# A change to a kernel

A Trainium2 kernel in raw Bass. Each change is traced through the code before it is run; then its result is given, and at the end why.

## The inputs

From the reference program:

~~~python
kernel_name = 'mk_prb_d1_jaxref_r8_7db5b9'
~~~

The reference program's inputs, by name, type and shape:

~~~text
L0_attn_hidden_states: float32 [16, 256, 256]
L0_attn_w_dkv: float32 [128, 256]
L0_attn_w_q: float32 [256, 256]
L0_attn_w_uk: float32 [256, 128]
L0_attn_w_uv: float32 [256, 128]
L0_attn_w_o: float32 [256, 256]
L0_ffn_gate_w: float32 [16, 256]
L0_ffn_expert_gate_up: float32 [16, 352, 256]
L0_ffn_expert_down: float32 [16, 256, 176]
L0_ffn_shared_gate_up: float32 [1408, 256]
L0_ffn_shared_down: float32 [256, 704]
L0_ffn_shared_gate_vec: float32 [1, 256]
~~~

## The kernel

This version passes the check below. Parts that the changes do not touch are left out, as marked.

~~~python
from contextlib import ExitStack
import numpy as np
import concourse.bass as bass
from concourse import mybir
F32 = mybir.dt.float32
F16 = mybir.dt.float16
BF16 = mybir.dt.bfloat16
U32 = mybir.dt.uint32
I32 = mybir.dt.int32
ALU = mybir.AluOpType
ACT = mybir.ActivationFunctionType
AX_X = mybir.AxisListType.X
P = 128
B, S, H = 16, 256, 256
TOK = B * S
HEADS, HD, KV = 16, 16, 128
E, TOPK, I, SI = 16, 4, 176, 704
KC = H // P
GT = 512
NG = TOK // GT
TT = GT // P
BG = GT // S
NF = -(-SI // P)
TILES = TOK // P
SLOT_TILES = (TOK * TOPK + E * (P - 1)) // P
U = 4
SLOT_TILES = -(-SLOT_TILES // U) * U
NR = E + 1
EPS = 1e-5
NEWTON = 4
LN_STEPS = 4 + 3 * NEWTON
GU = 2 * I
EW = KC * GU + 2 * H
FW = 2 * KC * P + H
W_F = E * EW
W_Q = W_F + NF * FW
W_DKV = W_Q + KC * H
W_UKV = W_DKV + KC * KV
W_O = W_UKV + 2 * H
W_R = W_O + KC * H
RPAD = 32
W_ALL = W_R + KC * RPAD
CH = 2 * FW
SMALL = [(W_ALL - CH, CH), (W_Q, W_ALL - CH - W_Q)]
SHARED = [(c, CH) for c in range(W_F, W_Q, CH)]
assert NF % 2 == 0 and EW <= CH and len(SMALL) == 2 and E == 2 * NG
XS, WS = 16.0, 256.0
XW = XS * WS
QS = 4.0
SC = QS * QS * HD ** 0.5
PS = 1024.0
SLOPE = 0.0625
NEG = -(2.0 ** 100)
UNITS = 12
QT = S // P
BANK_S, BANK_T, BANK_O, BANK_X = (0, 1, 2), (3, 4), 5, (6, 7)
LAG_T, LAG_LO, LAG_V = 2, 3, 4
def unit(u):
    if u < 4:
        return 0, [2 * (4 * (u // 2) + j) + u % 2 for j in range(4)], 1
    u -= 4
    return 1, [2 * (2 * (u // 2) + j) + u % 2 for j in range(2)], 2
def lagged(n, s, lag):
    if isinstance(n, int) and (n * UNITS + s - lag < 0 or n * UNITS + s - lag >= B * UNITS):
        return None
    return (s - lag) % UNITS
def build(nc, x, wall, ident, mask, auxq, auxk, iota, tri, tids, jrow, out):
    x_v = x.rearrange("(g t p) h -> g p t h", p=P, t=TT)
    xb_v = x.rearrange("(n t p) h -> n p t h", p=P, t=QT)
    out_v = out.rearrange("(g t p) h -> g p t h", p=P, t=TT)
    xn_d = nc.dram_tensor("xn_d", (TOK, H), F32, kind="Internal").ap()
    xn_v = xn_d.rearrange("(g t p) h -> g p t h", p=P, t=TT)
    base_d = nc.dram_tensor("base_d", (B, P, QT * H), F32, kind="Internal").ap()
    ids_d = nc.dram_tensor("ids_d", (P * SLOT_TILES, 1), I32, kind="Internal").ap()
    y_d = nc.dram_tensor("y_d", (SLOT_TILES * P, H), F32, kind="Internal").ap()
    with ExitStack() as ctx:
        def sb(name, shape, dt=F32):
            return ctx.enter_context(nc.sbuf_tensor(name, shape, dt))
        def sem(name):
            return ctx.enter_context(nc.semaphore(name))
        bank = [ctx.enter_context(nc.psum_tensor(f"bank{i}", [P, 512], F32)) for i in range(8)]
        bank16 = [b[:, :].bitcast(F16) for b in bank]
        whi = sb("whi", [P, W_ALL], F16)
        wlo = sb("wlo", [P, W_ALL], F16)
        xhi = sb("xhi", [P, KC, TOK], F16)
        xlo = sb("xlo", [P, KC, TOK], F16)
        idf = sb("idf", [P, P])
        idh = sb("idh", [P, P], F16)
        idb = sb("idb", [P, P], BF16)
        maskb = sb("maskb", [P, P], BF16)
        trih = sb("trih", [P, P], F16)
        onesh = sb("onesh", [P, P], F16)
# ... lines 93 to 98 left out
        place = sb("place", [P, TILES * TOPK], I32)
        ids = sb("ids", [P, SLOT_TILES], I32)
        idp = sb("idp", [P, 2, TOPK + 1], I32)
        texp = sb("texp", [1, SLOT_TILES], I32)
        arena = sb("arena", [P, 17628])
        def view(at, shape, dt=F32):
            n = int(np.prod(shape))
            n32 = n if dt in (F32, I32, U32) else n // 2
            v = arena[:, at:at + n32]
            if dt != F32:
                v = v.bitcast(dt)
            names = "abcd"[:len(shape)]
            if len(shape) > 1:
                v = v.rearrange(f"p ({' '.join(names)}) -> p {' '.join(names)}", **dict(zip(names[1:], shape[1:])))
            return v, at + n32
        xin, a = view(0, [TT, H])
# ... lines 115 to 117 left out
        stage = [stage0, stage1]
# ... lines 119 to 129 left out
        eq, a = view(a, [TILES, E, TOPK], F16)
        msk, a = view(a, [TILES, E], F16)
        e4, a = view(a, [TILES, TOPK])
        tz, a = view(a, [TILES])
        s4, a = view(a, [TILES])
        r4, a = view(a, [TILES])
        cnt, a = view(a, [E], F16)
        nti, a = view(a, [E], I32)
        nth, a = view(a, [E], I32)
        scan0, a = view(a, [2 * E])
        scan1, a = view(a, [2 * E])
        slf, a = view(a, [TILES, E])
        prod, a = view(a, [TILES, E * TOPK])
        slk, a = view(a, [TILES * TOPK])
        pf, a = view(a, [TILES * TOPK])
        ti, a = view(a, [TILES * TOPK], I32)
        jr, a = view(a, [SLOT_TILES])
        ge, a = view(a, [SLOT_TILES, E])
        te, a = view(a, [SLOT_TILES])
        maskf, a = view(a, [P])
        trif, a = view(a, [P])
        xres, a = view(0, [QT, H])
        base, a = view(a, [QT, H])
        qT, a = view(a, [8, 2 * S], F16)
        kT, a = view(a, [8, 2 * S], F16)
# ... lines 155 to 162 left out
        prob, a = view(a, [3, 4, P])
        pthi, a = view(a, [4, 4 * P], F16)
        ptlo, a = view(a, [4, 4 * P], F16)
        onat, a = view(a, [2, QT, H])
        ohi, a = view(a, [KC, S], F16)
        olo, a = view(a, [KC, S], F16)
        xg, a = view(a, [U, H])
        idc, a = view(a, [U], I32)
        xgh, a = view(a, [2, KC * P], F16)
        xgl, a = view(a, [2, KC * P], F16)
        sg, a = view(a, [2, I])
        hx, a = view(a, [2, 2 * P])
        hth, a = view(a, [2, 2 * P], F16)
        htl, a = view(a, [2, 2 * P], F16)
        yb, a = view(a, [U, H])
        baser, a = view(0, [TT, H])
        yout, a = view(a, [TT, H])
        yg, a = view(a, [TT, TOPK, H])
# ... lines 181 to 186 left out
        const_in = sem("const_in")
        w_in = [sem(f"w_in{i}") for i in range(2)]
        whi_done = sem("whi_done")
        small_done = sem("small_done")
        wlo_done = sem("wlo_done")
        prep = sem("prep")
        zero_done = sem("zero_done")
        x_in = sem("x_in")
# ... lines 195 to 201 left out
        rt_ps = sem("rt_ps")
        lg_done = sem("lg_done")
        rt_step = sem("rt_step")
        top_done = sem("top_done")
        e4_done = sem("e4_done")
        pl_step = sem("pl_step")
        cnt_done = sem("cnt_done")
        pos_ps = sem("pos_ps")
        place_done = sem("place_done")
        copy_done = [sem(f"copy_done{i}") for i in range(2)]
        idc_done = sem("idc_done")
        idy_done = sem("idy_done")
        scat = [sem(f"scat{i}") for i in range(2)]
# ... lines 215 to 273 left out
        def cols(off, n, m):
            return whi[:, off + n * m:off + (n + 1) * m], wlo[:, off + n * m:off + (n + 1) * m]
        def link(eng, sem_, base_, ins, n):
            ins.then_inc(sem_, 1)
            eng.wait_ge(sem_, base_ + n)
        def attention(eng, step, extra, drain):
            def batch(n, half):
                for s in range(UNITS):
                    step(n, s, half, extra)
            for s in range(UNITS):
                extra(-1, s, 1)
            batch(0, 0)
            with eng.Fori(0, (B - 2) // 2) as i:
                batch(2 * i + 1, 1)
                batch(2 * i + 2, 0)
            batch(B - 1, 1)
            for s in range(drain):
                step(B, s, 0, lambda n, s, half: None)
            for s in range(UNITS):
                extra(B, s, 0)
        def expert_rounds(eng, steps):
            last = SLOT_TILES // U
            def take(i, u, k):
                n = i * U + u - k
                r = i if u >= k else i - 1
                if steps[k] is None or (isinstance(i, int) and not 0 <= n < SLOT_TILES):
                    return
                steps[k](*((n, (u - k) % U, r) if k == 3 else (n, (u - k) % U)))
# ... lines 302 to 311 left out
        @block.sync
        def _(sp):
            for s, n in ((xs_done, 16), (wlo_done, 2), (o_used, 1), (bs_done, 16),
                         (tx_ps, U), (xgl_done, 2), (h_done, 2), (htl_done, 2), (y_done[0], 1), (y_done[1], 1),
                         *((s, 16) for s in ys_done), (f_done, 2), (d_used, 4), (tok_done, 4), (out_done, 16)):
                sp.sem_inc(s, n)
            for dst, src in ((idf[:, :], ident), (maskf[:, :], mask), (iot[:, :], iota), (trif[:, :], tri),
                             (aux[:, 0], auxq), (aux[:, 1], auxk), (tid[:, :], tids), (jr[0:1, :], jrow)):
                sp.dma_start(dst, src).then_inc(const_in, 16)
            sp.dma_start(xin, x_v[0]).then_inc(x_in, 16)
            for n, (c, m) in enumerate(SMALL):
                sp.dma_start(stage[n][:, 0:m], wall[:, c:c + m]).then_inc(w_in[n], 16)
            sp.wait_ge(small_done, 2)
            def expert_weights(g):
                for u in range(2):
                    sp.wait_ge(wlo_done, 2 * g + u + 1)
                    sp.dma_start(stage[u][:, 0:EW], wall[:, bass.ds((2 * g + u) * EW, EW)]).then_inc(w_in[u], 16)
            with sp.Fori(0, NG - 1) as g:
                expert_weights(g)
                sp.wait_ge(xn_done, g * TT + TT)
                sp.dma_start(xin, x_v[g + 1]).then_inc(x_in, 16)
                sp.dma_start(xn_v[g], xn).then_inc(xs_done, 16)
            expert_weights(NG - 1)
            sp.wait_ge(xn_done, NG * TT)
            sp.dma_start(xn_v[NG - 1], xn).then_inc(xs_done, 16)
            for n, (c, m) in enumerate(SHARED):
                sp.wait_ge(wlo_done, n + 1 + E)
                sp.dma_start(stage[n % 2][:, 0:m], wall[:, c:c + m]).then_inc(w_in[n % 2], 16)
            sp.wait_ge(zero_done, 1)
            sp.dma_start(ids_d.rearrange("(p j) a -> p (j a)", p=P), ids[:, :]).then_inc(zero_done, 16)
            sp.wait_ge(xs_done, 16 * NG + 16)
            sp.wait_ge(place_done, 2)
            sp.dma_start(xres, xb_v[0]).then_inc(xres_in, 16)
            with sp.Fori(0, B - 1) as n:
                sp.wait_ge(base_done, n + 1)
                sp.dma_start(base_d[n].rearrange("p (t h) -> p t h", t=QT), base).then_inc(bs_done, 16)
                sp.dma_start(xres, xb_v[n + 1]).then_inc(xres_in, 16)
            sp.wait_ge(base_done, B)
            sp.dma_start(base_d[B - 1].rearrange("p (t h) -> p t h", t=QT), base).then_inc(bs_done, 16)
            sp.wait_ge(bs_done, 16 * B + 16)
            base_v = base_d.rearrange("(g b) p h -> g p b h", b=BG)
            baser_v = baser.rearrange("p (b t) h -> p b (t h)", b=BG)
            sp.dma_start(baser_v, base_v[0]).then_inc(base_in, 16)
            with sp.Fori(0, SLOT_TILES // U) as i:
                for u in range(U):
                    sp.wait_ge(y_done[u % 2], i * (U // 2) + u // 2 + 2)
                    sp.dma_start(y_d.rearrange("(j p) h -> j p h", p=P)[i * U + u], yb[:, u]).then_inc(ys_done[u], 16)
            with sp.Fori(0, NG - 1) as g:
                sp.wait_ge(d_used, g * TT + 8)
                sp.dma_start(baser_v, base_v[g + 1]).then_inc(base_in, 16)
                sp.wait_ge(tok_done, g * TT + 8)
                sp.dma_start(out_v[g], yout).then_inc(out_done, 16)
            sp.wait_ge(tok_done, NG * TT + 4)
            sp.dma_start(out_v[NG - 1], yout).then_inc(out_done, 16)
            sp.wait_ge(out_done, 16 * NG + 16)
        @block.gpsimd
        def _(pool):
            nc.gpsimd.memset(ids[:, :], 0).then_inc(zero_done, 1)
            def weights_lo(count, u, c, m):
                pool.wait_ge(whi_done, count)
                nc.gpsimd.tensor_tensor(wlo[:, c], stage[u][:, 0:m], whi[:, c], ALU.subtract).then_inc(wlo_done, 1)
            with pool.Fori(0, NG) as g:
                for u in range(2):
                    weights_lo(2 * g + u + 3, u, bass.ds((2 * g + u) * EW, EW), EW)
            for n, (c, m) in enumerate(SHARED):
                weights_lo(n + 3 + E, n % 2, slice(c, c + m), m)
            pool.wait_ge(place_done, 2)
            pool.wait_ge(zero_done, 17)
            def scatter(i):
                for u in range(2):
                    t = 2 * i + (u - 2)
                    if not isinstance(i, int):
                        pool.wait_ge(scat[u], i * 64 - 64)
                    nc.gpsimd.tensor_copy(idp[:, u, 0:TOPK], place[:, bass.ds(t * TOPK, TOPK)])
                    nc.gpsimd.tensor_copy(idp[:, u, TOPK:TOPK + 1], tid[:, bass.ds(t, 1)]).then_inc(copy_done[u], 1)
                    pool.wait_ge(zero_done, 17)
                    pool.wait_ge(copy_done[u], i)
                    for k in range(TOPK):
                        nc.gpsimd.indirect_dma_start(ids_d, bass.IndirectOffsetOnAxis(idp[:, u, k:k + 1], 0),
                                                     idp[:, u, TOPK:TOPK + 1], None).then_inc(scat[u], 16)
            scatter(1)
            with pool.Fori(2, TILES // 2 + 1) as i:
                scatter(i)
            for i in range(2):
                pool.wait_ge(scat[i], 64 * TILES // 2)
            nc.gpsimd.dma_start(ids[:, :], ids_d.rearrange("(p j) a -> p (j a)", p=P)).then_inc(ids_in, 16)
            pool.wait_ge(ids_in, 16)
            pool.wait_ge(xs_done, 16 * NG + 16)
            with pool.Fori(0, SLOT_TILES // U) as i:
                for u in range(U):
                    pool.wait_ge(tx_ps, i * U + u + 1)
                    nc.gpsimd.tensor_copy(idc[:, u:u + 1], ids[:, bass.ds(i * U + u, 1)]).then_inc(idc_done, 1)
                    pool.wait_ge(zero_done, 17)
                    pool.wait_ge(idc_done, i * U + u + 1)
                    nc.gpsimd.indirect_dma_start(xg[:, u], None, xn_d,
                                                 bass.IndirectOffsetOnAxis(idc[:, u:u + 1], 0)).then_inc(xg_in[u], 16)
            for u in range(U):
                pool.wait_ge(ys_done[u], 16 * SLOT_TILES // U + 16)
            with pool.Fori(0, NG) as g:
                for t in range(TT):
                    pool.wait_ge(tok_done, g * TT + t + 1)
                    nc.gpsimd.tensor_copy(idy[:, t], slot[:, bass.ds((g * TT + t) * TOPK, TOPK)]).then_inc(idy_done, 1)
                    pool.wait_ge(zero_done, 17)
                    pool.wait_ge(idy_done, g * TT + t + 1)
                    for k in range(TOPK):
                        nc.gpsimd.indirect_dma_start(yg[:, t, k], None, y_d,
                                                     bass.IndirectOffsetOnAxis(idy[:, t, k:k + 1], 0)).then_inc(yg_in[t], 16)
        @block.scalar
        def _(act):
            def weights_hi(count, u, c, m):
                act.wait_ge(w_in[u], count)
                nc.scalar.activation(whi[:, c], stage[u][:, 0:m], ACT.Copy, scale=WS)
                nc.scalar.activation(stage[u][:, 0:m], stage[u][:, 0:m], ACT.Copy, scale=WS).then_inc(whi_done, 1)
            for n, (c, m) in enumerate(SMALL):
                act.wait_ge(w_in[n], 16)
# ... lines 427 to 441 left out
            def exps(n, u):
                qt, heads, nk = unit(u)
                act.wait_ge(bias_done, n * UNITS + u + 1)
                sc = bank[BANK_S[u % 3]][:, :].rearrange("p (h k) -> p h k", k=nk * P)
                pr = prob[:, u % 3].rearrange("p b k -> p (b k)").rearrange("p (h k) -> p h k", k=nk * P)
                for j in range(len(heads)):
                    last = nc.scalar.activation(pr[:, j], sc[:, j], ACT.Exp, bias=nbias[:, u % 3, j:j + 1], scale=1.0 / SC)
                last.then_inc(exp_done, 1)
            def extra(n, s, half):
                m = n + 1
                here = not isinstance(n, int) or n < B - 1
                to = 1 - half
                if s == 0 and here:
                    act.wait_ge(c_ps, m + 1)
                    nc.scalar.activation(chi, bank[BANK_X[1]][:, 0:S], ACT.Copy, scale=XS / XW).then_inc(chi_done, 1)
                if s == 1 and here:
                    act.wait_ge(q_ps, m + 1)
                    src = bank[BANK_X[0]][:, :].rearrange("p (h a d) -> p h a d", a=1, d=HD)
                    nc.scalar.activation(qs.rearrange("p t h (a d) -> p (t h) a d", a=4)[:, :, 0:3:2],
                                         src.broadcast_to([P, QT * HEADS, 2, HD]), ACT.Copy,
                                         scale=QS / XW).then_inc(qhi_done, 1)
                if s in (3, 4) and here:
                    t = s - 3
                    x_ = bank[BANK_X[1 - t]]
                    act.wait_ge(kv_ps, m * QT + t + 1)
                    src = x_[:, 0:H].rearrange("p (h a d) -> p h a d", a=1, d=HD)
                    nc.scalar.activation(ks[:, t, :, 0:2 * HD].rearrange("p h (a d) -> p h a d", a=2),
                                         src.broadcast_to([P, HEADS, 2, HD]), ACT.Copy, scale=QS / XW)
                    nc.scalar.activation(vs[:, to * QT + t, :, 0:HD], x_[:, H:2 * H].rearrange("p (h d) -> p h d", d=HD),
                                         ACT.Copy, scale=XS / XW).then_inc(kvhi_done, 1)
                if s in (7, 9) and here:
                    t = (s - 7) // 2
                    act.wait_ge(qT_ps, m * QT + t + 1)
                    nc.scalar.copy(qT[:, :, to * S + t * P:to * S + (t + 1) * P],
                                   bank16[BANK_X[1]].rearrange("p (c q) -> p c q", c=8)).then_inc(qT_done, 1)
                if s == 5 and (not isinstance(n, int) or n > 0):
                    act.wait_ge(oT_ps, n)
                    nc.scalar.activation(ohi.rearrange("p c q -> p (c q)"), bank[BANK_X[1]][:, :],
                                         ACT.Copy).then_inc(ohi_done, 1)
            def step(n, s, half, extra):
                if s:
                    extra(n, s - 1, half)
                if lagged(n, s, LAG_T) is not None:
                    act.wait_ge(pt_ps, n * UNITS + s - LAG_T + 1)
                    nc.scalar.activation(pthi[:, (s - LAG_T) % 4], bank[BANK_T[(s - LAG_T) % 2]][:, :], ACT.Copy,
                                         scale=PS).then_inc(pthi_done, 1)
                if lagged(n, s, 0) is not None:
                    exps(n, s)
            attention(act, step, extra, LAG_T)
            def rows_hi(n, u):
                act.wait_ge(tx_ps, n + 1 + U)
                nc.scalar.activation(xgh[:, u % 2], bank[u % 2][:, 0:2 * P], ACT.Copy, scale=XS).then_inc(xgh_done, 1)
            def silu(n, u):
                act.wait_ge(gu_ps, n + 1)
                nc.scalar.activation(sg[:, u % 2], bank[2 + u % 2][:, 0:I], ACT.Silu, scale=1.0 / XW).then_inc(sg_done, 1)
            def inner_hi(n, u):
                act.wait_ge(th_ps, n + 1)
                nc.scalar.activation(hth[:, u % 2], bank[4 + u % 2][:, 0:2 * P], ACT.Copy).then_inc(hth_done, 1)
            def rows_out(n, u, rounds):
                if u % 2:
                    return
                act.wait_ge(y_ps, n + 1)
                act.wait_ge(ys_done[u], rounds * 16 + 16)
                nc.scalar.activation(yb[:, u], bank[6][:, 0:H], ACT.Copy, scale=1.0 / XW).then_inc(y_done[0], 1)
# ... lines 506 to 511 left out
                      .then_inc(silu_done, 1)
                    act.wait_ge(f_done, g * NF + f + 3)
                    nc.scalar.activation(hhi[:, f % 2], hf[:, f % 2], ACT.Copy).then_inc(fhi_done, 1)
        @block.vector
        def _(dve):
            V = nc.vector
            dve.wait_ge(const_in, 16 * 8)
            V.tensor_copy(idh[:, :], idf[:, :])
            V.tensor_copy(idb[:, :], idf[:, :])
            V.tensor_copy(maskb[:, :], maskf[:, :])
            V.tensor_copy(trih[:, :], trif[:, :])
            V.memset(onesh[:, :], 1.0)
            V.memset(scan0, 0.0)
            V.memset(scan1, 0.0).then_inc(prep, 1)
            V.memset(hx[:, :, I:2 * P], 0.0)
            for n, (c, m) in enumerate(SMALL):
                dve.wait_ge(whi_done, n + 1)
                V.scalar_tensor_tensor(wlo[:, c:c + m], stage[n][:, 0:m], WS, whi[:, c:c + m], ALU.mult, ALU.subtract)\
                 .then_inc(small_done, 1)
            def norm(g):
                dve.wait_ge(x_in, g * 16 + 16)
                for t in range(TT):
                    last = V.bn_stats(stats[:, t], xin[:, t])
                last.then_inc(stat_done, 1)
                dve.wait_ge(stat_done, g + 1)
                V.memset(nwt, 0.0)
                for t in range(TT):
                    last = V.bn_aggr(mv[:, t], stats[:, t])
                last.then_inc(ln_stat, 1)
                dve.wait_ge(ln_stat, g * LN_STEPS + 1)
                n = 1
                def step(ins):
                    nonlocal n
                    n += 1
                    link(dve, ln_stat, g * LN_STEPS, ins, n)
                step(V.tensor_scalar(var, mv[:, :, 1], EPS, None, ALU.add))
                step(V.tensor_scalar(rstd.bitcast(I32), var.bitcast(I32), 1, None, ALU.logical_shift_right))
                step(V.tensor_scalar(rstd.bitcast(I32), rstd.bitcast(I32), -1.0, float(0x5F3759DF), ALU.mult, ALU.add))
                for _ in range(NEWTON):
                    step(V.scalar_tensor_tensor(nwt, rstd, -0.5, rstd, ALU.mult, ALU.mult))
                    step(V.tensor_tensor(nwt, nwt, var, ALU.mult))
                    step(V.scalar_tensor_tensor(rstd, nwt, 1.5, rstd, ALU.add, ALU.mult))
                assert n == LN_STEPS
                dve.wait_ge(xs_done, g * 16 + 16)
                for t in range(TT):
                    V.tensor_scalar(xn[:, t], xin[:, t], mv[:, t, 0:1], rstd[:, t:t + 1],
                                    ALU.subtract, ALU.mult).then_inc(xn_done, 1)
            STEPS = 4
            def top(g):
                dve.wait_ge(rt_ps, g + 1)
                n = 0
                def step(ins):
                    nonlocal n
                    n += 1
                    link(dve, rt_step, g * STEPS, ins, n)
                V.tensor_copy(lg[:, :, 0:NR], bank[2][:, 0:TT * RPAD].rearrange("p (t e) -> p t e", t=TT)[:, :, 0:NR])\
                 .then_inc(lg_done, 1)
                dve.wait_ge(prep, 1)
                dve.wait_ge(lg_done, g + 1)
                for t in range(TT):
# ... lines 572 to 585 left out
                with nc.allow_low_precision("zeros and ones"):
                    V.tensor_reduce(msk[:, bass.ds(g * TT, TT)], eq[:, bass.ds(g * TT, TT)], AX_X, ALU.add)\
                     .then_inc(top_done, 1)
                assert n == STEPS
            def rows_turned_lo(g):
                for c in range(KC):
                    dve.wait_ge(xhi_done, g * KC + c + 1)
                    V.scalar_tensor_tensor(xlo[:, c, bass.ds(g * GT, GT)], bank[c][:, :], XS, xhi[:, c, bass.ds(g * GT, GT)],
                                           ALU.mult, ALU.subtract).then_inc(xlo_done, 1)
            norm(0)
            with dve.Fori(0, NG - 1) as g:
                rows_turned_lo(g)
                norm(g + 1)
                top(g)
            rows_turned_lo(NG - 1)
            top(NG - 1)
            done = 0
            def step(ins):
                nonlocal done
                done += 1
                link(dve, pl_step, 0, ins, done)
            dve.wait_ge(top_done, NG)
            with nc.allow_low_precision("counts up to 32"):
                V.tensor_reduce(cnt, msk.rearrange("p t e -> p e t"), AX_X, ALU.add).then_inc(cnt_done, 1)
            dve.wait_ge(e4_done, 1)
            step(V.tensor_reduce(s4, e4, AX_X, ALU.add))
            step(V.reciprocal(r4, s4))
            V.tensor_tensor(cw4[:, :, :], e4, r4.rearrange("p (t a) -> p t a", a=1).broadcast_to([P, TILES, TOPK]), ALU.mult)
            V.tensor_scalar(sgate[:, :], tz, 1.0, 0.5 / XW, ALU.add, ALU.mult)
            dve.wait_ge(pos_ps, 2)
            step(V.tensor_scalar(nti, bank[1][:, 0:E], float(P - 1), None, ALU.add))
            step(V.tensor_scalar(nth, nti, P.bit_length() - 1, None, ALU.logical_shift_right))
            a_, b_ = scan0, scan1
            step(V.tensor_copy(a_[:, E:2 * E], nth))
            for d in (1, 2, 4, 8):
                step(V.tensor_tensor(b_[:, E:2 * E], a_[:, E:2 * E], a_[:, E - d:2 * E - d], ALU.add))
                a_, b_ = b_, a_
            first = a_[:, E - 1:2 * E - 1]
            step(V.scalar_tensor_tensor(slf, first.rearrange("p (a e) -> p a e", a=1).broadcast_to([P, TILES, E]), float(P),
                                        bank[0][:, :].rearrange("p (t e) -> p t e", e=E), ALU.mult, ALU.add))
            step(V.tensor_tensor(prod.rearrange("p t (e k) -> p t e k", k=TOPK).rearrange("p t e k -> p (t e) k"),
                                 eq.rearrange("p t e k -> p (t e) k"),
                                 slf.rearrange("p t (e a) -> p (t e) a", a=1).broadcast_to([P, TILES * E, TOPK]), ALU.mult))
            step(V.tensor_reduce(slk.rearrange("p (t k) -> p t k", k=TOPK),
                                 prod.rearrange("p t (e k) -> p t k e", k=TOPK), AX_X, ALU.add))
            step(V.tensor_copy(slot[:, :], slk))
            step(V.tensor_scalar(ti, slot[:, :], P - 1, None, ALU.bitwise_and))
            step(V.tensor_copy(pf, ti))
            step(V.tensor_scalar(ti, slot[:, :], P.bit_length() - 1, None, ALU.logical_shift_right))
            step(V.tensor_copy(slk, ti))
            step(V.scalar_tensor_tensor(place[:, :], pf, float(SLOT_TILES), slk, ALU.mult, ALU.add))
            step(V.tensor_tensor(ge[0:1], jr[0:1, :].rearrange("p (j a) -> p j a", a=1).broadcast_to([1, SLOT_TILES, E]),
                                 first[0:1].rearrange("p (a e) -> p a e", a=1).broadcast_to([1, SLOT_TILES, E]), ALU.is_ge))
            step(V.tensor_reduce(te[0:1], ge[0:1], AX_X, ALU.add))
            V.tensor_scalar(texp[:, :], te[0:1], float(EW), float(-EW), ALU.mult, ALU.add).then_inc(place_done, 1)
            dve.wait_ge(place_done, 1)
            dve.wait_ge(xs_done, 16 * NG + 16)
            dve.wait_ge(wlo_done, 2 + E + len(SHARED))
            V.memset(vs[:, :, :, HD:HD + 1], 1.0)
            V.memset(qs[:, :, :, 48:64], 0.0)
            V.memset(ks[:, :, :, 48:64], 0.0).then_inc(place_done, 1)
            dve.wait_ge(place_done, 2)
            for t in range(QT):
                for n, buf in enumerate((qs, ks)):
                    last = V.tensor_copy(buf[:, t, :, 48:50], aux[:, n, t:t + 1, 0:2].broadcast_to([P, HEADS, 2]))
            last.then_inc(aux_done, 1)
            def tile_out(n, qt, half):
                dve.wait_ge(pv_ps, n * UNITS + (12 if qt else 4))
                o = bank[BANK_O][:, :].rearrange("p (h c) -> p h c", h=HEADS)
                V.reciprocal(rrec[:, qt].rearrange("p (h a) -> p h a", a=1), o[:, :, HD:HD + 1]).then_inc(rrec_done, 1)
                dve.wait_ge(rrec_done, n * QT + qt + 1)
                V.tensor_tensor(onat[:, half, qt].rearrange("p (h d) -> p h d", d=HD), o[:, :, 0:HD],
                                rrec[:, qt].rearrange("p (h a) -> p h a", a=1).broadcast_to([P, HEADS, HD]),
                                ALU.mult).then_inc(o_used, 1)
            def row_max(n, u):
                qt, heads, nk = unit(u)
                dve.wait_ge(s_ps, n * UNITS + u + 1)
                V.tensor_reduce(nmax[:, u % 3, 0:len(heads)],
                                bank[BANK_S[u % 3]][:, :].rearrange("p (h k) -> p h k", k=nk * P),
                                AX_X, ALU.max, negate=True).then_inc(max_done, 1)
            def bias(n, u):
                heads = unit(u)[1]
                dve.wait_ge(max_done, n * UNITS + u + 1)
                V.tensor_scalar(nbias[:, u % 3, 0:len(heads)], nmax[:, u % 3, 0:len(heads)], 1.0 / SC, None,
                                ALU.mult).then_inc(bias_done, 1)
            def extra(n, s, half):
                m = n + 1
                here = not isinstance(n, int) or n < B - 1
                before = not isinstance(n, int) or n > 0
                to = 1 - half
                if s == 0 and here:
                    dve.wait_ge(chi_done, m + 1)
                    V.scalar_tensor_tensor(clo, bank[BANK_X[1]][:, 0:S], XS / XW, chi, ALU.mult, ALU.subtract)\
                     .then_inc(clo_done, 1)
                if s == 1 and here:
                    dve.wait_ge(qhi_done, m + 1)
                    qv = qs.rearrange("p t h d -> p (t h) d")
                    V.scalar_tensor_tensor(qv[:, :, HD:2 * HD], bank[BANK_X[0]][:, :].rearrange("p (h d) -> p h d", d=HD),
                                           QS / XW, qv[:, :, 0:HD], ALU.mult, ALU.subtract).then_inc(qlo_done, 1)
                if s in (3, 4) and here:
                    t = s - 3
                    x_ = bank[BANK_X[1 - t]]
                    dve.wait_ge(kvhi_done, m * QT + t + 1)
                    V.scalar_tensor_tensor(ks[:, t, :, 2 * HD:3 * HD], x_[:, 0:H].rearrange("p (h d) -> p h d", d=HD),
                                           QS / XW, ks[:, t, :, 0:HD], ALU.mult, ALU.subtract)
                    v = vs[:, to * QT + t]
                    V.scalar_tensor_tensor(v[:, :, HD + 2:2 * HD + 2], x_[:, H:2 * H].rearrange("p (h d) -> p h d", d=HD),
                                           XS / XW, v[:, :, 0:HD], ALU.mult, ALU.subtract).then_inc(kvlo_done, 1)
                if s in (6, 10) and here:
                    t = (s - 6) // 4
                    dve.wait_ge(kT_ps, m * QT + t + 1)
                    V.tensor_copy(kT[:, :, to * S + t * P:to * S + (t + 1) * P],
                                  bank16[BANK_X[0]].rearrange("p (c q) -> p c q", c=8)).then_inc(kT_done, 1)
                if s == 5 and before:
                    dve.wait_ge(ohi_done, n)
                    V.scalar_tensor_tensor(olo.rearrange("p c q -> p (c q)"), bank[BANK_X[1]][:, :], 1.0,
                                           ohi.rearrange("p c q -> p (c q)"), ALU.mult, ALU.subtract).then_inc(olo_done, 1)
                if s == 8 and before:
                    dve.wait_ge(xres_in, n * 16)
                    dve.wait_ge(bs_done, n * 16)
                    dve.wait_ge(wo_ps, n)
                    V.scalar_tensor_tensor(base.rearrange("p t h -> p (t h)"), bank[BANK_X[0]][:, :], 1.0 / XW,
                                           xres.rearrange("p t h -> p (t h)"), ALU.mult, ALU.add).then_inc(base_done, 1)
            def step(n, s, half, extra):
                if lagged(n, s, 0) is not None:
                    row_max(n, s)
                if s in (7, 11):
                    extra(n, s - 1, half)
                if lagged(n, s, 0) is not None:
                    bias(n, s)
                if lagged(n, s, LAG_LO) is not None:
                    dve.wait_ge(pthi_done, n * UNITS + s - LAG_LO + 1)
                    V.scalar_tensor_tensor(ptlo[:, (s - LAG_LO) % 4], bank[BANK_T[(s - LAG_LO) % 2]][:, :], PS,
                                           pthi[:, (s - LAG_LO) % 4], ALU.mult, ALU.subtract).then_inc(ptlo_done, 1)
                v = lagged(n, s, LAG_V)
                if v == 3:
                    tile_out(n, 0, half)
                if v == 11:
                    tile_out(n - 1, 1, 1 - half)
                if s and s not in (7, 11):
                    extra(n, s - 1, half)
            attention(dve, step, extra, LAG_V)
            def rows_lo(n, u):
                dve.wait_ge(xgh_done, n + 1)
                V.scalar_tensor_tensor(xgl[:, u % 2], bank[u % 2][:, 0:2 * P], XS, xgh[:, u % 2], ALU.mult,
                                       ALU.subtract).then_inc(xgl_done, 1)
            def inner(n, u):
                dve.wait_ge(sg_done, n + 1)
                V.scalar_tensor_tensor(hx[:, u % 2, 0:I], bank[2 + u % 2][:, I:2 * I], XS / XW, sg[:, u % 2],
                                       ALU.mult, ALU.mult).then_inc(h_done, 1)
            def inner_lo(n, u):
                dve.wait_ge(hth_done, n + 1)
                V.scalar_tensor_tensor(htl[:, u % 2], bank[4 + u % 2][:, 0:2 * P], 1.0, hth[:, u % 2], ALU.mult,
                                       ALU.subtract).then_inc(htl_done, 1)
            def rows_out(n, u, rounds):
                if u % 2 == 0:
                    return
                dve.wait_ge(y_ps, n + 1)
                dve.wait_ge(ys_done[u], rounds * 16 + 16)
                V.tensor_scalar(yb[:, u], bank[7][:, 0:H], 1.0 / XW, None, ALU.mult).then_inc(y_done[1], 1)
            expert_rounds(dve, (rows_lo, inner, inner_lo, rows_out))
            def shared_inner(g, f):
                dve.wait_ge(silu_done, g * NF + f + 1)
                dve.wait_ge(u_ps, g * NF + f + 1)
                V.scalar_tensor_tensor(hf[:, f % 2], bank[2 * (f % 2) + 1][:, :], XS / XW, sgs[:, f % 2],
                                       ALU.mult, ALU.mult).then_inc(f_done, 1)
                dve.wait_ge(fhi_done, g * NF + f + 1)
                V.tensor_tensor(hlo[:, f % 2], hf[:, f % 2], hhi[:, f % 2], ALU.subtract).then_inc(flo_done, 1)
            def shared_out(g):
                dve.wait_ge(base_in, g * 16 + 16)
                dve.wait_ge(d_ps, g * NF + NF)
                for t in range(TT):
                    V.scalar_tensor_tensor(acc[:, t, 0], bank[4 + t // 2][:, (t % 2) * H:(t % 2 + 1) * H],
                                           sgate[:, bass.ds(g * TT + t, 1)], baser[:, t], ALU.mult,
                                           ALU.add).then_inc(d_used, 1)
# ... lines 761 to 785 left out
        def _(pe):
            mm = nc.tensor.matmul
            def three(dst, pairs, start=True, stop=True, **more):
                n = 0
                for (lh, ll), (rh, rl) in pairs:
                    for a, b in ((lh, rh), (lh, rl), (ll, rh)):
                        last = mm(dst, a, b, start=start and n == 0, stop=stop and n == 3 * len(pairs) - 1, **more)
                        n += 1
                return last
            pe.wait_ge(prep, 1)
            pe.wait_ge(small_done, 2)
            with pe.Fori(0, NG) as g:
                pe.wait_ge(xn_done, g * TT + TT)
# ... lines 799 to 803 left out
                pe.wait_ge(xlo_done, g * KC + KC)
                for t in range(TT):
                    ts = bass.ds(g * GT + t * P, P)
                    last = three(bank[2][:, t * RPAD:t * RPAD + NR],
                                 [((xhi[:, k, ts], xlo[:, k, ts]), [w[:, 0:NR] for w in cols(W_R, k, RPAD)]) for k in range(KC)])
                last.then_inc(rt_ps, 1)
            pe.wait_ge(top_done, NG)
            mskf = msk.rearrange("p t e -> p (t e)")
            for d in range(1, TILES):
                mm(bank[0][:, d * E:], onesh[:, :], mskf[:, 0:(TILES - d) * E], start=d == 1, stop=False,
                   skip_group_check=True)
            last = mm(bank[0][:, :], trih[:, :], mskf, start=False, stop=True, skip_group_check=True)
            last.then_inc(pos_ps, 1)
            pe.wait_ge(cnt_done, 1)
            mm(bank[1][:, 0:E], onesh[:, :], cnt, start=True, stop=True).then_inc(pos_ps, 1)
            pe.wait_ge(aux_done, 1)
            def scores(n, u, half):
                qt, heads, nk = unit(u)
                dst = bank[BANK_S[u % 3]][:, :].rearrange("p (h k) -> p h k", k=nk * P)
                if u == 0:
                    pe.wait_ge(qT_done, n * QT + QT)
                    pe.wait_ge(kT_done, n * QT + QT)
                if not isinstance(n, int) or n * UNITS + u >= 3:
                    pe.wait_ge(exp_done, n * UNITS + u - 2)
                b0 = half * S
                for j, h in enumerate(heads):
                    r = 64 * (h % 2)
                    last = mm(dst[:, j], qT[r:r + 64, h // 2, b0 + qt * P:b0 + (qt + 1) * P],
                              kT[r:r + 64, h // 2, b0:b0 + nk * P],
                              start=j == 0, stop=False, skip_group_check=True)
                last = mm(dst[:, :, (nk - 1) * P:nk * P], idb[:, :],
                          maskb[:, :].rearrange("p (a k) -> p a k", a=1).broadcast_to([P, len(heads), P]),
                          start=False, stop=True, skip_group_check=True)
                last.then_inc(s_ps, 1)
            def transpose_probs(n, s):
                m = s - LAG_T
                pe.wait_ge(exp_done, n * UNITS + m + 1)
                if not isinstance(n, int) or n * UNITS + m >= 2:
                    pe.wait_ge(ptlo_done, n * UNITS + m - 1)
                for i in range(4):
                    last = nc.tensor.transpose(bank[BANK_T[m % 2]][:, i * P:(i + 1) * P], prob[:, m % 3, i], idf[:, :])
                last.then_inc(pt_ps, 1)
# ... lines 846 to 921 left out
            def step(n, s, half, extra):
                if lagged(n, s, 0) is not None:
                    scores(n, s, half)
                if lagged(n, s, LAG_T) is not None:
                    transpose_probs(n, s)
                v = lagged(n, s, LAG_V)
                if v is not None:
                    values(n, s, v, half if s >= LAG_V else 1 - half)
                extra(n, s, half)
            attention(pe, step, extra, LAG_V)
            pe.wait_ge(wlo_done, 2 + E + len(SHARED))
            pe.wait_ge(base_done, B)
            offs = [pe.alloc_register(f"expert_columns{u}") for u in range(U)]
            def expert(n, u):
                pe.reg_load(offs[u], texp[0:1, bass.ds(n, 1)])
            def columns_of(u):
                return pe.snap(offs[u], min_val=0, max_val=(E - 1) * EW)
            def rows(n, u, rounds):
                pe.wait_ge(xg_in[u], rounds * 16 + 16)
                pe.wait_ge(xgl_done, n + 1)
                for c in range(KC):
                    last = nc.tensor.transpose(bank[u % 2][:, c * P:(c + 1) * P], xg[:, u, c * P:(c + 1) * P], idf[:, :])
                last.then_inc(tx_ps, 1)
            def gate_up(n, u):
                off = columns_of(u)
                pe.wait_ge(xgl_done, n + 3)
                pe.wait_ge(h_done, n + 1)
                three(bank[2 + u % 2][:, 0:GU],
                      [((xgh[:, u % 2, c * P:(c + 1) * P], xgl[:, u % 2, c * P:(c + 1) * P]),
                        [w[:, bass.ds(off + c * GU, GU)] for w in (whi, wlo)]) for c in range(KC)]).then_inc(gu_ps, 1)
            def turn(n, u):
                pe.wait_ge(h_done, n + 3)
                pe.wait_ge(htl_done, n + 1)
                for c in range(2):
                    last = nc.tensor.transpose(bank[4 + u % 2][:, c * P:(c + 1) * P], hx[:, u % 2, c * P:(c + 1) * P], idf[:, :])
                last.then_inc(th_ps, 1)
            def down(n, u, rounds):
                off = columns_of(u)
                pe.wait_ge(htl_done, n + 3)
                pe.wait_ge(y_done[u % 2], rounds * 2 + u // 2 + 1)
                three(bank[6 + u % 2][:, 0:H],
                      [((hth[:, u % 2, c * P:(c + 1) * P], htl[:, u % 2, c * P:(c + 1) * P]),
                        [w[:, bass.ds(off + KC * GU + c * H, H)] for w in (whi, wlo)]) for c in range(2)]).then_inc(y_ps, 1)
            last_round = SLOT_TILES // U
            def take(i, u):
                for k, stepk in enumerate((rows, gate_up, turn, down)):
                    n = i * U + u - k
                    if k == 2 and not (isinstance(i, int) and i * U + u >= SLOT_TILES):
                        expert(i * U + u, u)
                    if isinstance(i, int) and not 0 <= n < SLOT_TILES:
                        continue
                    r = i if u >= k else i - 1
                    if k in (0, 3):
                        stepk(n, (u - k) % U, r)
                    else:
                        stepk(n, (u - k) % U)
# ... lines 978 to 1020 left out
    def chunked(w, n):
        return w.T.reshape(-1, P, n).transpose(1, 0, 2).reshape(P, -1)
# ... lines 1023 to 1030 left out
def constants():
# ... lines 1032 to 1039 left out
    iota = np.tile(np.arange(E, dtype=f32), (P, 1))
# ... lines 1041 to 1044 left out
def kernel(**inputs):
# ... lines 1046 to 1057 left out
    args = [nc.dram_tensor(f"in_{n}", v.shape, mybir.dt.from_np(v.dtype), kind="ExternalInput").ap()
            for n, v in arrays.items()]
    out = nc.dram_tensor("out", (TOK, H), F32, kind="ExternalOutput").ap()
# ... lines 1061 to 1064 left out
~~~

## The check

Each version is built for the chip and then run in the instruction-level simulator with its race detector on. The run must end, and the outputs must be finite and agree with the reference within bounds. A version can fail by a data race, a semaphore race, a deadlock, NaN or inf, wrong values, a read of memory that it has not written, or a refusal by the build. The simulator fills memory that was never written with NaN and refuses most reads of bytes that still belong to an earlier tile. The race detector takes semaphore waits and drains, with what follows from them, as order. Queue order serves between TensorE's matmuls and transposes, except in the row-tile case below; on another engine it does not order a compute instruction's write after an earlier compute instruction's read, whatever the distance. It also counts as data races, when nothing orders them, two engines on one PSUM bank and 32-partition quadrant, reads included; two matmuls from different row tiles of one tiling mode into one bank and quadrant; and two Pool instructions in which different Q7 cores both read or both write the same 16 partitions, the cores being counted from each operand's start partition. A wait on an engine's compute instruction covers its earlier compute instructions. Most reads of SBUF or PSUM bytes last written under another tensor's name are refused, padding included.

## Change 1, to the kernel above

~~~diff
--- before.py
+++ after.py
@@ -23,6 +23,7 @@
 NF = -(-SI // P)
 TILES = TOK // P
 SLOT_TILES = (TOK * TOPK + E * (P - 1)) // P
+PRE = 1
 U = 4
 SLOT_TILES = -(-SLOT_TILES // U) * U
 NR = E + 1
@@ -133,7 +134,7 @@
         tz, a = view(a, [TILES])
         s4, a = view(a, [TILES])
         r4, a = view(a, [TILES])
-        cnt, a = view(a, [E], F16)
+        pre, a = view(a, [2, (TILES + 1) * E], F16)
         nti, a = view(a, [E], I32)
         nth, a = view(a, [E], I32)
         scan0, a = view(a, [2 * E])
@@ -143,9 +144,6 @@
         slk, a = view(a, [TILES * TOPK])
         pf, a = view(a, [TILES * TOPK])
         ti, a = view(a, [TILES * TOPK], I32)
-        jr, a = view(a, [SLOT_TILES])
-        ge, a = view(a, [SLOT_TILES, E])
-        te, a = view(a, [SLOT_TILES])
         maskf, a = view(a, [P])
         trif, a = view(a, [P])
         xres, a = view(0, [QT, H])
@@ -166,12 +164,15 @@
         onat, a = view(a, [2, QT, H])
         ohi, a = view(a, [KC, S], F16)
         olo, a = view(a, [KC, S], F16)
+        hx, a = view(a, [2, 2 * P])
+        firsts, b = view(a, [E])
+        jr, b = view(b, [SLOT_TILES])
+        ge, b = view(b, [SLOT_TILES, E])
         xg, a = view(a, [U, H])
         idc, a = view(a, [U], I32)
         xgh, a = view(a, [2, KC * P], F16)
         xgl, a = view(a, [2, KC * P], F16)
         sg, a = view(a, [2, I])
-        hx, a = view(a, [2, 2 * P])
         hth, a = view(a, [2, 2 * P], F16)
         htl, a = view(a, [2, 2 * P], F16)
         yb, a = view(a, [U, H])
@@ -205,7 +206,8 @@
         top_done = sem("top_done")
         e4_done = sem("e4_done")
         pl_step = sem("pl_step")
-        cnt_done = sem("cnt_done")
+        pre_done = sem("pre_done")
+        te_step = sem("te_step")
         pos_ps = sem("pos_ps")
         place_done = sem("place_done")
         copy_done = [sem(f"copy_done{i}") for i in range(2)]
@@ -315,10 +317,10 @@
                          (tx_ps, U), (xgl_done, 2), (h_done, 2), (htl_done, 2), (y_done[0], 1), (y_done[1], 1),
                          *((s, 16) for s in ys_done), (f_done, 2), (d_used, 4), (tok_done, 4), (out_done, 16)):
                 sp.sem_inc(s, n)
+            sp.dma_start(xin, x_v[0]).then_inc(x_in, 16)
             for dst, src in ((idf[:, :], ident), (maskf[:, :], mask), (iot[:, :], iota), (trif[:, :], tri),
                              (aux[:, 0], auxq), (aux[:, 1], auxk), (tid[:, :], tids), (jr[0:1, :], jrow)):
                 sp.dma_start(dst, src).then_inc(const_in, 16)
-            sp.dma_start(xin, x_v[0]).then_inc(x_in, 16)
             for n, (c, m) in enumerate(SMALL):
                 sp.dma_start(stage[n][:, 0:m], wall[:, c:c + m]).then_inc(w_in[n], 16)
             sp.wait_ge(small_done, 2)
@@ -392,6 +394,15 @@
             scatter(1)
             with pool.Fori(2, TILES // 2 + 1) as i:
                 scatter(i)
+            width = E
+            while width > 1:
+                width //= 2
+                pool.wait_ge(te_step, E.bit_length() - width.bit_length())
+                nc.gpsimd.tensor_tensor(ge[0:1, :, 0:width], ge[0:1, :, 0:width], ge[0:1, :, width:2 * width],
+                                        ALU.add).then_inc(te_step, 1)
+            pool.wait_ge(te_step, E.bit_length())
+            nc.gpsimd.tensor_scalar(texp[:, :], ge[0:1, :, 0], float(EW), float(-EW), ALU.mult, ALU.add).then_inc(te_step, 1)
+            pool.wait_ge(te_step, E.bit_length() + 1)
             for i in range(2):
                 pool.wait_ge(scat[i], 64 * TILES // 2)
             nc.gpsimd.dma_start(ids[:, :], ids_d.rearrange("(p j) a -> p (j a)", p=P)).then_inc(ids_in, 16)
@@ -515,19 +526,6 @@
         @block.vector
         def _(dve):
             V = nc.vector
-            dve.wait_ge(const_in, 16 * 8)
-            V.tensor_copy(idh[:, :], idf[:, :])
-            V.tensor_copy(idb[:, :], idf[:, :])
-            V.tensor_copy(maskb[:, :], maskf[:, :])
-            V.tensor_copy(trih[:, :], trif[:, :])
-            V.memset(onesh[:, :], 1.0)
-            V.memset(scan0, 0.0)
-            V.memset(scan1, 0.0).then_inc(prep, 1)
-            V.memset(hx[:, :, I:2 * P], 0.0)
-            for n, (c, m) in enumerate(SMALL):
-                dve.wait_ge(whi_done, n + 1)
-                V.scalar_tensor_tensor(wlo[:, c:c + m], stage[n][:, 0:m], WS, whi[:, c:c + m], ALU.mult, ALU.subtract)\
-                 .then_inc(small_done, 1)
             def norm(g):
                 dve.wait_ge(x_in, g * 16 + 16)
                 for t in range(TT):
@@ -593,6 +591,20 @@
                     V.scalar_tensor_tensor(xlo[:, c, bass.ds(g * GT, GT)], bank[c][:, :], XS, xhi[:, c, bass.ds(g * GT, GT)],
                                            ALU.mult, ALU.subtract).then_inc(xlo_done, 1)
             norm(0)
+            dve.wait_ge(const_in, 16 * 8)
+            V.tensor_copy(idh[:, :], idf[:, :])
+            V.tensor_copy(idb[:, :], idf[:, :])
+            V.tensor_copy(maskb[:, :], maskf[:, :])
+            V.tensor_copy(trih[:, :], trif[:, :])
+            V.memset(onesh[:, :], 1.0)
+            V.memset(scan0, 0.0)
+            V.memset(pre, 0.0)
+            V.memset(scan1, 0.0).then_inc(prep, 1)
+            V.memset(hx[:, :, I:2 * P], 0.0)
+            for n, (c, m) in enumerate(SMALL):
+                dve.wait_ge(whi_done, n + 1)
+                V.scalar_tensor_tensor(wlo[:, c:c + m], stage[n][:, 0:m], WS, whi[:, c:c + m], ALU.mult, ALU.subtract)\
+                 .then_inc(small_done, 1)
             with dve.Fori(0, NG - 1) as g:
                 rows_turned_lo(g)
                 norm(g + 1)
@@ -605,14 +617,25 @@
                 done += 1
                 link(dve, pl_step, 0, ins, done)
             dve.wait_ge(top_done, NG)
+            mskf = msk.rearrange("p t e -> p (t e)")
+            src = 0
             with nc.allow_low_precision("counts up to 32"):
-                V.tensor_reduce(cnt, msk.rearrange("p t e -> p e t"), AX_X, ALU.add).then_inc(cnt_done, 1)
+                step(V.tensor_copy(pre[:, 0, E:], mskf))
+                for d in (1, 2, 4, 8, 16):
+                    n = d * E
+                    V.tensor_copy(pre[:, 1 - src, 0:n + E], pre[:, src, 0:n + E])
+                    ins = V.tensor_tensor(pre[:, 1 - src, n + E:], pre[:, src, n + E:], pre[:, src, E:-n], ALU.add)
+                    src = 1 - src
+                    if d < TILES // 2:
+                        step(ins)
+                ins.then_inc(pre_done, 1)
+            assert src == PRE
             dve.wait_ge(e4_done, 1)
             step(V.tensor_reduce(s4, e4, AX_X, ALU.add))
             step(V.reciprocal(r4, s4))
             V.tensor_tensor(cw4[:, :, :], e4, r4.rearrange("p (t a) -> p t a", a=1).broadcast_to([P, TILES, TOPK]), ALU.mult)
             V.tensor_scalar(sgate[:, :], tz, 1.0, 0.5 / XW, ALU.add, ALU.mult)
-            dve.wait_ge(pos_ps, 2)
+            dve.wait_ge(pos_ps, 1)
             step(V.tensor_scalar(nti, bank[1][:, 0:E], float(P - 1), None, ALU.add))
             step(V.tensor_scalar(nth, nti, P.bit_length() - 1, None, ALU.logical_shift_right))
             a_, b_ = scan0, scan1
@@ -621,6 +644,7 @@
                 step(V.tensor_tensor(b_[:, E:2 * E], a_[:, E:2 * E], a_[:, E - d:2 * E - d], ALU.add))
                 a_, b_ = b_, a_
             first = a_[:, E - 1:2 * E - 1]
+            V.tensor_copy(firsts[0:1], first[0:1])
             step(V.scalar_tensor_tensor(slf, first.rearrange("p (a e) -> p a e", a=1).broadcast_to([P, TILES, E]), float(P),
                                         bank[0][:, :].rearrange("p (t e) -> p t e", e=E), ALU.mult, ALU.add))
             step(V.tensor_tensor(prod.rearrange("p t (e k) -> p t e k", k=TOPK).rearrange("p t e k -> p (t e) k"),
@@ -633,11 +657,7 @@
             step(V.tensor_copy(pf, ti))
             step(V.tensor_scalar(ti, slot[:, :], P.bit_length() - 1, None, ALU.logical_shift_right))
             step(V.tensor_copy(slk, ti))
-            step(V.scalar_tensor_tensor(place[:, :], pf, float(SLOT_TILES), slk, ALU.mult, ALU.add))
-            step(V.tensor_tensor(ge[0:1], jr[0:1, :].rearrange("p (j a) -> p j a", a=1).broadcast_to([1, SLOT_TILES, E]),
-                                 first[0:1].rearrange("p (a e) -> p a e", a=1).broadcast_to([1, SLOT_TILES, E]), ALU.is_ge))
-            step(V.tensor_reduce(te[0:1], ge[0:1], AX_X, ALU.add))
-            V.tensor_scalar(texp[:, :], te[0:1], float(EW), float(-EW), ALU.mult, ALU.add).then_inc(place_done, 1)
+            V.scalar_tensor_tensor(place[:, :], pf, float(SLOT_TILES), slk, ALU.mult, ALU.add).then_inc(place_done, 1)
             dve.wait_ge(place_done, 1)
             dve.wait_ge(xs_done, 16 * NG + 16)
             dve.wait_ge(wlo_done, 2 + E + len(SHARED))
@@ -724,6 +744,9 @@
                     tile_out(n - 1, 1, 1 - half)
                 if s and s not in (7, 11):
                     extra(n, s - 1, half)
+            V.tensor_tensor(ge[0:1], jr[0:1, :].rearrange("p (j a) -> p j a", a=1).broadcast_to([1, SLOT_TILES, E]),
+                            firsts[0:1].rearrange("p (a e) -> p a e", a=1).broadcast_to([1, SLOT_TILES, E]),
+                            ALU.is_ge).then_inc(te_step, 1)
             attention(dve, step, extra, LAG_V)
             def rows_lo(n, u):
                 dve.wait_ge(xgh_done, n + 1)
@@ -807,15 +830,10 @@
                     last = three(bank[2][:, t * RPAD:t * RPAD + NR],
                                  [((xhi[:, k, ts], xlo[:, k, ts]), [w[:, 0:NR] for w in cols(W_R, k, RPAD)]) for k in range(KC)])
                 last.then_inc(rt_ps, 1)
-            pe.wait_ge(top_done, NG)
-            mskf = msk.rearrange("p t e -> p (t e)")
-            for d in range(1, TILES):
-                mm(bank[0][:, d * E:], onesh[:, :], mskf[:, 0:(TILES - d) * E], start=d == 1, stop=False,
-                   skip_group_check=True)
-            last = mm(bank[0][:, :], trih[:, :], mskf, start=False, stop=True, skip_group_check=True)
-            last.then_inc(pos_ps, 1)
-            pe.wait_ge(cnt_done, 1)
-            mm(bank[1][:, 0:E], onesh[:, :], cnt, start=True, stop=True).then_inc(pos_ps, 1)
+            pe.wait_ge(pre_done, 1)
+            mm(bank[0][:, :], onesh[:, :], pre[:, PRE, 0:TILES * E], start=True, stop=False)
+            mm(bank[0][:, :], trih[:, :], msk.rearrange("p t e -> p (t e)"), start=False, stop=True)
+            mm(bank[1][:, 0:E], onesh[:, :], pre[:, PRE, TILES * E:], start=True, stop=True).then_inc(pos_ps, 1)
             pe.wait_ge(aux_done, 1)
             def scores(n, u, half):
                 qt, heads, nk = unit(u)
@@ -931,6 +949,7 @@
             attention(pe, step, extra, LAG_V)
             pe.wait_ge(wlo_done, 2 + E + len(SHARED))
             pe.wait_ge(base_done, B)
+            pe.wait_ge(te_step, E.bit_length() + 1)
             offs = [pe.alloc_register(f"expert_columns{u}") for u in range(U)]
             def expert(n, u):
                 pe.reg_load(offs[u], texp[0:1, bass.ds(n, 1)])
~~~

### Trace

1. The diff, in order.
- `PRE = 1` is added; `cnt` gives way to `pre`, F16, [2, 33·16].
- `jr`, `ge`, `te` leave the routing area. `hx` moves ahead of `xg`; `firsts`, `jr`, `ge` are laid from the offset where `xg` begins.
- `cnt_done` gives way to `pre_done`, `te_step`.
- SP issues the `xin` load before the constants.
- Pool gains a halving sum over `ge` and the write of `texp`.
- DVE: setup moves behind `norm(0)` and gains `V.memset(pre, 0.0)`; a prefix sum fills `pre`; the `pos_ps` wait drops to 1; `firsts` is copied; `place_done` moves to the write of `place`; the `is_ge` moves to just before `attention`.
- PE: three matmuls into banks 0 and 1 replace 33; a wait on `te_step` is added.

2. Layout. `firsts`, `jr`, `ge` take 16 + 144 + 2304 = 2464 words. From the same start, `xg` takes 1024, `idc` 4, `xgh` and `xgl` 256 each, `sg` 352, `hth` and `htl` 256 each: 2404 words, so `ge` also covers 60 words of `yb`. The end of that chain is unchanged, since `hx` only changes place. The routing area gains 528 − 8 words and loses 2592, so it shrinks. All views belong to the one tensor `arena`. The `stage` views lie in lines left out, so their overlap with `jr` or `hx` cannot be computed.

3. Who overwrites the `ge` region? Pool's gathers into `xg` and its copy into `idc` follow `pool.wait_ge(te_step, E.bit_length() + 1)`, value 6, which covers the `texp` instruction and, through the chain, DVE's read of `jr` and `firsts`. The writers of `xgh`, `sg`, `hth`, `yb` follow PE's expert matmuls and transposes, and PE now waits for `te_step` 6. The reuse is ordered.

4. Setup behind `norm(0)`. `norm(0)` waits on `x_in` 16 and `xs_done` 16, the latter given by SP's `sem_inc` at the start; neither needs `small_done`. SP's `wait_ge(small_done, 2)` is met after the setup, as `whi_done` comes from ACT. PE waits on `prep` and `small_done` before its loop. No cycle forms. `const_in` still counts eight DMAs. `V.memset(pre, 0.0)` precedes the memset that raises `prep`, and `top` holds `dve.wait_ge(prep, 1)`, so it is complete before `pre` is used.

5. Prefix sum, values. Block 0 (16 columns) stays zero; blocks 1 to 32 get `mskf`. For d = 1, n = 16: columns 0:32 are copied; 32:528 receive src[32:528] + src[16:512], 496 each. For d = 16, n = 256: 0:272 are copied; 272:528 receive src[272:528] + src[16:272], 256 each. After five rounds block j holds tiles 0 to j−1 summed. `src` runs 1, 0, 1, 0, 1, which equals `PRE`. Counts up to 32 are exact in F16.

6. Prefix sum, order. Rounds d = 1, 2, 4, 8 end in `step`, which waits on the add and so covers the copy before it. Each round's copy and add write disjoint columns of the other half; the half overwritten was last read in the round before, which was waited on. Round 16 skips `step` and raises `pre_done` only, so `pl_step` stays in count with `done`. PE's wait on `pre_done` covers the copy and the writes of `msk` behind `top_done`.

7. PE. Bank 0 gets ones × blocks 0 to 31 (512 columns, one bank) with `start=True`, then `trih` × `msk` adds: the same sum as the 32 matmuls removed. Bank 1 gets block 32, the totals. The single increment sits on the last matmul; the Trainium skill, "PSUM — Partial Sum Buffer", states that matmuls complete in program order, so `pos_ps` 1 covers both banks. The removed wait on `top_done` is implied by `pre_done`.

8. `firsts` and `place_done`. The copy reads `first` after the last scan `step`; the next `step` covers its write. `place_done` reaches 1 on `place`, DVE waits for it, then the memsets raise it to 2. The `is_ge` reads only `jr` and `firsts` and writes `ge`, behind the waits on `wlo_done` and `xs_done`. `is_ge` on F32 was already run on DVE.

9. Pool's tree, counts. `E.bit_length()` is 5. Width 8 waits for 5 − 4 = 1 (DVE's increment), width 4 for 2, width 2 for 3, width 1 for 4; the four adds raise the value to 5; `texp` waits for 5 and raises 6. Each wait can be met by one increment only. DVE reaches `is_ge` after `place_done` 2 without needing Pool beyond `wlo_done`, so no deadlock arises. All operands lie on partition 0 in SBUF, served by core 0. `texp` is I32 written from F32 exact integers up to 15 × 1216; the Trainium skill does not say whether Pool refuses that conversion, and a small risk of refusal remains.

10. Pool's tree, neighbours. Inside `scatter` and the gather loops each `tensor_copy(...).then_inc(...)` is followed by `pool.wait_ge(zero_done, 17)`, already met, and only then by the wait on the copy's own semaphore. DVE's `top` shows the same form with `prep`. These look like spacers, placed where loop-dependent values occur. The new waits are on constants in straight code, as in the use of `link` on `pl_step`, where increment and wait on one semaphore are adjacent with one instruction each. The first add follows the end of the `Fori` and its wait on `te_step` 1; the last scatter copies touch `idp`, not `ge`.

11. `hx` padding. `V.memset(hx[:, :, I:2 * P], 0.0)` runs in setup, and `turn` transposes all 256 columns. Does anything overwrite it? `hx` now follows `olo` and precedes the shared region, so `firsts` starts past it. Before the change it lay 1892 words further on. Whether the early phase's views reach the new place: the routing area after `stage` shrank by 2072 words, which moves it away, but the offsets in lines 115 to 129 and 155 to 162 are left out. A rough count helps: xres and base 1024, qT and kT 4096, prob 1536, pthi and ptlo 2048, onat 1024, ohi and olo 512, giving 10240 plus the unprinted views. The expert chain after `olo` is 512 + 2404 + 1024 = 3940, so with 17628 words `hx` starts at no more than 13688. The early chain: xin and xn 2048, two stages of 1536, eq 1024, msk 256, pre 528, slf 512, prod 2048, others near 1000, about 10500 plus small unprinted views. qs, ks (1024 each) and vs add over 2000 to 10240, placing `hx` above 12200, clear of it; `jr` lies higher still, so its early DMA survives until `is_ge`.

12. Weighing. No printed line shows a certain fault. The riskiest new access is Pool's `xg` gather and the expert writers over `jr` and `ge`, closed by the two waits on `te_step` 6. Residual risks, in order: a refusal of the Pool instructions or of the F16 add at build time, an overlap hidden in unprinted views, a semaphore complaint on `te_step`, which two engines increment in a strict chain. The forecast is a pass.

Verdict before the run: it passes the check (chance of passing: 66 in 100).

### Result

The version passed the check.

## Why change 1 passed

A near version failed with a data race:

~~~text
RaceCondition: Single-core race (core 0)
WRITE(arena) without proper synchronization with prior op READ(arena) which is Pool instruction #230, but this WRITE is only synchronized with Pool instructions through #228.
Prior Instruction I-392 :  PL TensorScalarPtr wait:S[te_step]>=5 out=[dt.int32@texp_set:[[144, 1], [1, 144]]] in=[dt.float32@arena_set+14360:[[17628, 1], [16, 144]], 1216, -1216] op0=AluOpType.mult reverse0=False op1=AluOpType.add reverse1=False apply_transpose=False is_tensor_scalar_addr=False is_scalar_tensor_tensor=False is_tensor_tensor_scan=False negate_second_output=False  update:S[te_step]++1
[cut]
~~~

From that version to this one:

~~~diff
--- before.py
+++ after.py
@@ -403,4 +403,5 @@
             pool.wait_ge(te_step, E.bit_length())
             nc.gpsimd.tensor_scalar(texp[:, :], ge[0:1, :, 0], float(EW), float(-EW), ALU.mult, ALU.add).then_inc(te_step, 1)
+            pool.wait_ge(te_step, E.bit_length() + 1)
             for i in range(2):
                 pool.wait_ge(scat[i], 64 * TILES // 2)
~~~

The weak spot is the new overlay of `firsts`, `jr` and `ge` on `xg` and `idc`. The message places `ge` at `arena_set+14360`, so `xg` starts 16 + 144 words lower, at 14200, and `idc` starts at 15224 = 14360 + 54 × 16. That word is among those that the `texp` instruction I-392 reads at step 16.

The deciding rule comes from the check and the message: on Pool, queue order does not order a write after an earlier read. The writer is cut from the message. It is likely the first `tensor_copy(idc[:, u:u + 1], ...)`. Its `tx_ps` wait is already met by SP's initial increment of `U`, so PE's wait on `te_step` does not cover it. The `scat` and `ids_in` waits follow DMAs, and the message counts order only through #228, short of #230.

`pool.wait_ge(te_step, E.bit_length() + 1)` waits for 6, which only I-392 raises. In the original kernel DVE read `ge` before `place_done`, which Pool waited on.

The Trainium skill, "TensorE: Matmul & The Clock Gate", calls GPSIMD per-Q7 strict FIFO, and both accesses to that word lie on partition 0. It states no hazard for this pair, so the check is stricter than the page. The chip was not run.

The trace in hindsight. The forecast was right. Step 3 decided it: it named Pool's wait for `te_step` 6 as the order for the `idc` copy and the `xg` gathers.

Step 12 ranked the `xg` gather and the expert writers as riskiest; the likely first writer is the `idc` copy, since the gather also waits on `idc_done`.

Step 11 rested on left-out views, and step 10's account of the spacer waits was a guess. The offset 14360 puts `hx` at 14200 − 512 = 13688, exactly step 11's bound.

The pass settles, for the build and simulator, the Pool conversion to I32, the F16 add, overlap in unprinted views and the two-engine chain on `te_step`.

To carry over. When scratch views are laid over buffers of a later phase, check every later writer for a wait or an explicit drain, its own or through other engines, that orders it behind the scratch's last reader, including writers on the reader's own engine. A wait that an initial `sem_inc` already meets gives no order on the first trips.
